# A change to a kernel

A Trainium2 kernel in Tile for eight cores. Each change is traced through the code before it is run; then its result is given, and at the end why.

## The inputs

From the reference program:

~~~python
kernel_name = 'mk_conv_preact_d1_conv_nhwc128_34a615'
_drawn_inputs = setup_float32
def setup_float32(seed: int = 0):
    np.random.seed(seed)
    _w = jnp.asarray
    def _rec_inputs():
        import jax
        import jax.numpy as jnp
        _gk = jax.random.key(0)
        x = -1.904e-05 + 0.9999 * jax.random.normal(jax.random.fold_in(_gk, 1), (8, 200, 288, 128), jnp.float32)
        return x
    x = _rec_inputs()
    def _L0_conv_setup():
        import jax, jax.numpy as jnp
        import numpy as np
        B, N, L, D, K = (8, 200, 288, 128, 128)
        key = jax.random.key(0)
        ks = jax.random.split(key, 6)
        s = 1.0 / np.sqrt(D)
        return {'X': jax.random.normal(ks[0], (B, N, L, D), dtype=jnp.float32), 'pattern': jax.random.normal(ks[1], (K, D), dtype=jnp.float32), 'Wq': jax.random.normal(ks[2], (D, D), dtype=jnp.float32) * s, 'bq': jax.random.normal(ks[3], (D,), dtype=jnp.float32) * s, 'Wk': jax.random.normal(ks[4], (D, D), dtype=jnp.float32) * s, 'bk': jax.random.normal(ks[5], (D,), dtype=jnp.float32) * s}
    _L0_conv_all = _L0_conv_setup()
    _L0_conv_in = {k: v for k, v in _L0_conv_all.items() if k in ('pattern', 'Wq', 'bq', 'Wk', 'bk', )}
    del _L0_conv_all
    return {
        "x": x,
        "L0_conv_pattern": _L0_conv_in["pattern"],
        "L0_conv_Wq": _L0_conv_in["Wq"],
        "L0_conv_bq": _L0_conv_in["bq"],
        "L0_conv_Wk": _L0_conv_in["Wk"],
        "L0_conv_bk": _L0_conv_in["bk"],
    }
def setup_float32(seed=0):
    import zlib
    import numpy as np
    out = dict(_drawn_inputs(seed))
    spreads = {}
    factors = {'L0_conv_bq': 4.64, 'L0_conv_bk': 8.0}
    for name, (base, spread) in spreads.items():
        noise = np.random.default_rng([zlib.crc32(name.encode()), seed]).standard_normal(out[name].shape)
        drawn = base * np.exp(spread * noise) if base else spread * noise
        out[name] = jnp.asarray(drawn.astype(out[name].dtype))
    for name, factor in factors.items():
        out[name] = (out[name] * factor).astype(out[name].dtype)
    return out
def setup_inputs():
    return {k: jnp.asarray(v).astype(jnp.bfloat16) for k, v in setup_float32(0).items()}
~~~

## The kernel

This version passes the check below.

~~~python
import concourse.bass as bass
from concourse import mybir
from concourse.masks import make_identity
from concourse.libnrt import (
    PhysicalAddress,
    get_dma_mask_from_physical,
    logical_to_physical_core_id,
)
BF = mybir.dt.bfloat16
F32 = mybir.dt.float32
ACTF = mybir.ActivationFunctionType
ALU = mybir.AluOpType
AX = mybir.AxisListType
CORES = 8
ALL = [list(range(CORES))]
B, TOK, D, K = 8, 57600, 128, 128
LOC = TOK // CORES
NT = LOC // 128
MAIN = CORES * NT * 128
NG = 32
EPS = 1e-5
CH = [8] * 7
NOSYNC = mybir.DependencyInfo(mybir.DependencyClass.NoSync, mybir.DependencyReason.DATA)
SYNC = mybir.DependencyInfo(mybir.DependencyClass.Sync, mybir.DependencyReason.DATA)
def input_shard_spec():
    return {}
def _route(arm, to_rank):
    rank = arm.logical % CORES
    dst = logical_to_physical_core_id(arm.logical - rank + to_rank, arm.node_id_4, trn_type="TRN2")
    pa = PhysicalAddress.from_phys(dst, node_id=arm.node_id_4)
    return dict(
        pid=pa.pnc,
        routing_id=pa.rid,
        dma_engine_mask=get_dma_mask_from_physical(arm.pa.phys, dst),
    )
def _lanes_from(arm, to_rank):
    return bin(_route(arm, to_rank)["dma_engine_mask"]).count("1")
def _lanes_into(arm, from_rank):
    rank = arm.logical % CORES
    src = logical_to_physical_core_id(arm.logical - rank + from_rank, arm.node_id_4, trn_type="TRN2")
    return bin(get_dma_mask_from_physical(src, arm.pa.phys)).count("1")
def kernel(tc, ins, outs):
    nc = tc.nc
    out = outs[0].rearrange("b h w d -> b (h w) d")
    xin = ins["x"].rearrange("b h w d -> b (h w) d")
    pid = nc.sync.partition_id()
    is0 = pid == 0
    not0 = pid != 0
    is1 = pid == 1
    base = nc.sync.snap(pid * (NT * 128))
    from contextlib import ExitStack
    with ExitStack() as es:
        const = es.enter_context(tc.sbuf_pool(name="const", bufs=1))
        xpool = es.enter_context(tc.sbuf_pool(name="xpool", bufs=5))
        spool = es.enter_context(tc.sbuf_pool(name="spool", bufs=3))
        work = es.enter_context(tc.sbuf_pool(name="work", bufs=4))
        lpool = es.enter_context(tc.sbuf_pool(name="land", bufs=5))
        small = es.enter_context(tc.sbuf_pool(name="small", bufs=2))
        ps1 = es.enter_context(tc.psum_pool(name="ps1", bufs=1))
        ps2 = es.enter_context(tc.psum_pool(name="ps2", bufs=2))
        class InOrder:
            def __init__(self, engine):
                self.engine = engine
            def __getattr__(self, name):
                verb = getattr(self.engine, name)
                return lambda *args, **kwargs: tc.keep_in_program_order(verb(*args, **kwargs))
        PE, ACT, DVE = InOrder(nc.tensor), InOrder(nc.scalar), InOrder(nc.vector)
        misc = ps1.tile([128, 512], F32, name="misc")
        nmp_of = [misc[:, 64 * (i + 1) : 64 * (i + 2)].bitcast(BF) for i in range(2)]
        z_of = [misc[:, 8 * i : 8 * i + 4] for i in range(2)]
        gms = ps1.tile([128, 512], F32, name="gm")
        gm_of = [gms[:, 256 * i : 256 * i + 129] for i in range(2)]
        pr, px = misc[:, 256 : 256 + 2 * NG], misc[:, 384:386]
        with tc.collective(replica_groups=ALL, shared_outs=[], sems=24, stream="ring") as cc:
            cc.wait_entry_barrier(synchronizes=[])
        x_tiles, stats, gathered, sums, mines = {}, {}, {}, {}, {}
        pushes = []
        def load(s, t0, t1, step, after=None):
            if t0 == 0:
                x_tiles[s] = xpool.tile([128, NT, D], BF, name="x")
            src = xin[s, bass.ds(base, NT * 128), :].rearrange("(p t) d -> p t d", p=128)
            for q in range(t0, t1, step):
                t = slice(q, min(q + step, t1))
                one = nc.sync.dma_start(out=x_tiles[s][:, t], in_=src[:, t])
                if after is not None:
                    tc.add_manual_dep(one.ins, after.ins.name, SYNC, reason="load order")
        def load_piece(s, p):
            if p == 0:
                x_tiles[s] = xpool.tile([128, NT, D], BF, name="x")
            t = slice(8 * p, 8 * p + 8)
            src = xin[s, bass.ds(base, NT * 128), :].rearrange("(p t) d -> p t d", p=128)
            nc.sync.dma_start(out=x_tiles[s][:, t], in_=src[:, t], cond=not0)
            stage = spool.tile([128, 8, D], BF, name="stage")
            src0 = xin[s, 0 : NT * 128, :].rearrange("(p t) d -> p t d", p=128)
            nc.sync.dma_start(out=stage[:], in_=src0[:, t], cond=is1)
            pushes.append((x_tiles[s][:, t], stage))
        nc.scalar.preload_act_table_set("natural_log_exp_and_others")
        xl = const.tile([128, 2, D], BF, name="xl")
        nc.sync.dma_start(
            out=xl[:], in_=xin[bass.ds(pid, 1), MAIN:TOK, :].rearrange("s (p t) d -> p (s t) d", p=128)
        )
        load(0, 0, 48, 16)
        load(0, 48, NT, 8)
        wq = const.tile([128, 128], BF, name="wq")
        wk = const.tile([128, 128], BF, name="wk")
        pat = const.tile([128, 128], BF, name="pat")
        bqb = const.tile([128, 1], BF, name="bqb")
        bkb = const.tile([128, 1], BF, name="bkb")
        nc.scalar.dma_start(out=wk[:], in_=ins["L0_conv_Wk"][:, :])
        nc.scalar.dma_start(out=pat[:], in_=ins["L0_conv_pattern"][:, :])
        nc.scalar.dma_start(out=wq[:], in_=ins["L0_conv_Wq"][:, :])
        nc.scalar.dma_start(out=bqb[:], in_=ins["L0_conv_bq"][:].rearrange("(d o) -> d o", o=1))
        nc.scalar.dma_start(out=bkb[:], in_=ins["L0_conv_bk"][:].rearrange("(d o) -> d o", o=1))
        load(1, 0, 35, 14)
        ones = const.tile([128, 128], BF, name="ones")
        DVE.memset(ones[:], 1.0)
        ident = const.tile([128, 128], BF, name="ident")
        make_identity(nc, ident[:])
        ident32 = const.tile([128, 128], F32, name="ident32")
        DVE.tensor_copy(out=ident32[:], in_=ident[:])
        signs = const.tile([CORES, 2], F32, name="signs")
        DVE.memset(signs[:, 0:1], -1.0)
        DVE.memset(signs[:, 1:2], 1.0)
        eps = const.tile([128, 1], F32, name="eps")
        DVE.memset(eps[:], EPS)
        gmat = const.tile([128, NG], F32, name="gmat")
        DVE.tensor_reduce(
            out=gmat[:], in_=ident32[:].rearrange("p (g c) -> p g c", c=4), axis=AX.X, op=ALU.add
        )
        DVE.tensor_scalar(gmat[:], gmat[:], 1.0 / (TOK * 4), None, op0=ALU.mult)
        own = const.tile([128, B], F32, name="own")
        DVE.memset(own[:], 0.0)
        vpid = nc.vector.partition_id()
        DVE.memset(own[:, bass.ds(vpid, 1)], 1.0)
        stl = const.tile([128, 2], F32, name="stl")
        DVE.memset(stl[:], 0.0)
        sel = const.tile([128, 4, 128], BF, name="sel")
        nmx = []
        for i in range(3):
            t = const.tile([128, 128], BF, name=f"nmx{i}")
            DVE.memset(t[:], 0.0)
            nmx.append(t)
        def square(gm, tile, start, stop):
            PE.matmul(gm[:, 0:128], lhsT=tile, rhs=tile, start=start, stop=stop, skip_group_check=True)
            PE.matmul(gm[:, 128:129], lhsT=tile, rhs=ones[:, 0:1], start=False, stop=stop, skip_group_check=True)
        def gram(s, t0, t1):
            for j in range(t0, t1):
                square(gm_of[s % 2], x_tiles[s][:, j, :], j == 0, j == NT - 1)
        def sums_in(gm):
            v = small.tile([128, 2], F32, name="v")
            dg = small.tile([128, 128], F32, name="dg")
            DVE.tensor_copy(out=v[:, 0:1], in_=gm[:, 128:129])
            DVE.tensor_tensor(out=dg[:], in0=gm[:, 0:128], in1=ident32[:], op=ALU.mult)
            DVE.tensor_reduce(out=v[:, 1:2], in_=dg[:], axis=AX.X, op=ALU.add)
            return v
        def by_group(v):
            for c in range(2):
                PE.matmul(pr[0:1, c * NG : (c + 1) * NG], lhsT=v[:, c : c + 1], rhs=gmat[:], start=True, stop=True)
        def sums_out(s):
            by_group(sums.pop(s))
            mine = small.tile([1, 2 * D], F32, name="mine")
            sums[-1] = DVE.scalar_tensor_tensor(
                out=mine[:].rearrange("p (g c) -> p g c", c=4),
                in0=lmine[:].unsqueeze(2).to_broadcast([1, 2 * NG, 4]),
                scalar=own[0:1, s : s + 1],
                in1=pr[0:1, 0 : 2 * NG].unsqueeze(2).to_broadcast([1, 2 * NG, 4]),
                op0=ALU.mult,
                op1=ALU.add,
            )
            mines[s] = mine
        def share(s, behind=False):
            every = small.tile([CORES, 2 * D], F32, name="every")
            past = [i for i in nc.cur_bb.bb.instructions if i.engine == mybir.EngineType.Pool][-1]
            with tc.collective(replica_groups=ALL, shared_outs=[every[:]], sems=1, stream="stats") as cc:
                if behind:
                    tc.add_manual_dep(cc.barrier_signals[0], past.name, NOSYNC, reason="behind the sends")
                inc = cc.remote_dma_broadcast_einops(
                    every[:], mines.pop(s)[:], remote_sem=cc.sems[0], repeat="R p f -> S (R p) f"
                )
                cc.wait_inc(cc.sems[0], inc, acquire=[every[:]])
                gathered[s] = every
                return cc.last_trigger
        def finish_stats(s):
            every = gathered.pop(s)
            for c in range(2):
                PE.matmul(px[:, c : c + 1], lhsT=every[:, c * D : (c + 1) * D], rhs=signs[:, c : c + 1], start=True, stop=True)
            yield
            st = const.tile([128, 2], F32, name=f"st{s}")
            m = small.tile([128, 2], F32, name="m")
            var = small.tile([128, 1], F32, name="var")
            DVE.tensor_copy(out=m[:], in_=px)
            DVE.scalar_tensor_tensor(
                out=var[:], in0=m[:, 0:1], scalar=m[:, 0:1], in1=m[:, 1:2], op0=ALU.mult, op1=ALU.subtract
            )
            DVE.tensor_scalar(var[:], var[:], -1.0, 0.0, op0=ALU.mult, op1=ALU.max)
            ACT.activation(out=var[:], in_=var[:], func=ACTF.Ln, bias=eps[:, 0:1])
            ACT.activation(out=st[:, 0:1], in_=var[:], func=ACTF.Exp, scale=-0.5)
            ACT.activation(out=st[:, 1:2], in_=st[:, 0:1], func=ACTF.Identity, scale=m[:, 0:1])
            stats[s] = st
            yield
            DVE.scalar_tensor_tensor(
                out=stl[:], in0=st[:], scalar=own[:, s : s + 1], in1=stl[:], op0=ALU.mult, op1=ALU.add
            )
        pcount = [0]
        def stage_transpose(g):
            n, x = g["n"], g["x"]
            xT = ps1.tile([128, 4, 128], BF, name="xT")
            for i in range(n):
                PE.transpose(xT[:, i, :], x[:, g["j0"] + i, :], ident[:])
            g["xT"] = xT
        def stage_norm(g):
            n, xT, st = g["n"], g["xT"], g["st"]()
            g["xh"] = xh = work.tile([128, 4, 128], BF, name="xh")
            ACT.activation(out=xh[:, 0:n], in_=xT[:, 0:n], func=ACTF.Identity, bias=st[:, 1:2], scale=st[:, 0:1])
        def stage_max(g):
            n, xh = g["n"], g["xh"]
            L = ps2.tile([128, 4, 128], F32, name="L")
            PE.matmul(
                L[:, 0:n], lhsT=ones[:], rhs=c2[:, 0 : n * 128], start=True, stop=False, skip_group_check=True
            )
            for i in range(n):
                PE.matmul(
                    L[:, i], lhsT=xh[:, i], rhs=a0[:], start=False, stop=i == n - 1, skip_group_check=True
                )
            nm = nmx[g["idx"] % 3]
            DVE.tensor_reduce(out=nm[:, 0:n], in_=L[:, 0:n], axis=AX.X, op=ALU.max, negate=True)
        def stage_exp(g, work_between):
            n, xh, nm = g["n"], g["xh"], nmx[g["idx"] % 3]
            nmp = nmp_of[g["idx"] % 2]
            PE.transpose(nmp, nm[:], ident[:])
            nmT = work.tile([128, 128], BF, name="nmT")
            ACT.copy(out=nmT[:], in_=nmp)
            LT = ps1.tile([128, 4, 128], F32, name="LT")
            PE.matmul(LT[:, 0:n], lhsT=a0[:], rhs=xh[:, 0:n], start=True, stop=False, skip_group_check=True)
            work_between()
            for i in range(n):
                PE.matmul(
                    LT[:, i], lhsT=sel[:, i, :], rhs=nmT[:], start=False, stop=i == n - 1, skip_group_check=True
                )
            g["wT"] = wT = work.tile([128, 4, 128], BF, name="wT")
            ACT.activation(out=wT[:, 0:n], in_=LT[:, 0:n], func=ACTF.Exp, bias=c0[:, 0:1])
        def stage_out(g):
            n, wT, x, res = g["n"], g["wT"], g["x"], g["res"]
            O = ps2.tile([128, 4, 128], F32, name="O")
            Z = z_of[g["idx"] % 2]
            for i in range(n):
                PE.matmul(O[:, i], lhsT=wT[:, i], rhs=pat[:], start=True, stop=True)
                PE.matmul(Z[:, i : i + 1], lhsT=wT[:, i], rhs=ones[:, 0:1], start=True, stop=True)
            rz = work.tile([128, 4], F32, name="rz")
            DVE.reciprocal(out=rz[:, 0:n], in_=Z[:, 0:n])
            for i in range(n):
                DVE.scalar_tensor_tensor(
                    out=res[:, g["r0"] + i], in0=O[:, i], scalar=rz[:, i : i + 1], in1=x[:, g["j0"] + i],
                    op0=ALU.mult, op1=ALU.add,
                )
        def send(res, n, store, push=False, last=False):
            land = lpool.tile([128, CORES - 1, n, 128], BF, name="land")
            shared = [land[:]]
            if push:
                xn, stage = pushes.pop(0)
                shared.append(xn)
            stream = pcount[0] % 3
            pcount[0] += 1
            with tc.collective(
                replica_groups=ALL, shared_outs=shared, sems=3 if push else 2, stream=stream, alternate_barrier_sems=True,
            ) as cc:
                for arm in tc.SwitchCoreId([mybir.EngineType.Pool]):
                    rank = arm.logical % CORES
                    if rank == 0:
                        got = [land[:]]
                        cc.wait_entry_barrier(synchronizes=[land[:]])
                        total = 16 * (CORES - 1)
                        if push:
                            total += _lanes_into(arm, 1)
                            got.append(xn)
                        cc.wait_inc(cc.sems[0], total, acquire=got)
                    else:
                        arrive, sent = cc.sems[0:2]
                        route, lanes = _route(arm, 0), _lanes_from(arm, 0)
                        parts = 16 // lanes
                        for q in range(parts):
                            t = slice(q * n // parts, (q + 1) * n // parts)
                            cc.remote_dma(land[:, rank - 1, t], res[:, t], remote_sem=arrive, local_sem=sent, **route)
                        cc.wait_inc(sent, 16, acquire_for_writing=[res[:, 0:n]], block_collective=last)
                        if rank == 1 and push:
                            cc.remote_dma(xn, stage[:], remote_sem=arrive, local_sem=cc.sems[2], **route)
                            cc.wait_inc(cc.sems[2], lanes, acquire_for_writing=[stage[:]], block_collective=last)
            store(res, land)
        def store_main(s, t0, n):
            view = out[s, 0:MAIN, :].rearrange("(r p t) d -> p r t d", r=CORES, p=128)
            def go(res, land):
                nc.sync.dma_start(out=view[:, 0, t0 : t0 + n, :], in_=res[:, 0:n], cond=is0, cond_hint=True)
                nc.sync.dma_start(out=view[:, 1:CORES, t0 : t0 + n, :], in_=land[:], cond=is0, cond_hint=True)
            return go
        def store_left(res, land):
            tail = out[:, MAIN:TOK, :].rearrange("s (p t) d -> p s t d", p=128)
            nc.sync.dma_start(out=tail[:, 0], in_=res[:, 0:2], cond=is0, cond_hint=True)
            nc.sync.dma_start(out=tail[:, 1:CORES], in_=land[:], cond=is0, cond_hint=True)
        def warm(n):
            t = ps2.tile([128, 4, 128], F32, name="O")
            for i in range(n):
                PE.matmul(t[:, 0], lhsT=ones[:], rhs=ones[:], start=True, stop=True)
        warm(34)
        wkT = const.tile([128, 128], F32, name="wkT")
        patT = const.tile([128, 128], F32, name="patT")
        wq32 = const.tile([128, 128], F32, name="wq32")
        pkT = const.tile([128, 128], F32, name="pkT")
        a0 = const.tile([128, 128], BF, name="a0")
        bq32 = const.tile([128, 128], F32, name="bq32")
        bk32 = const.tile([128, 1], F32, name="bk32")
        c0 = const.tile([128, 1], F32, name="c0")
        c2 = const.tile([128, 512], BF, name="c2")
        isq = 1.0 / float(D) ** 0.5
        tp = ps1.tile([128, 4, 128], BF, name="xT")
        for i, (src, dst) in enumerate(((wk, wkT), (pat, patT))):
            PE.transpose(tp[:, i, :], src[:], ident[:])
            DVE.tensor_copy(out=dst[:], in_=tp[:, i, :])
        DVE.tensor_copy(out=bk32[:], in_=bkb[:])
        warm(6)
        gml = ps1.tile([128, 4, 128], F32, name="LT")[:].rearrange("p t k -> p (t k)")
        for t in range(2):
            square(gml, xl[:, t, :], t == 0, t == 1)
        warm(4)
        pk = ps2.tile([128, 4, 128], F32, name="L")
        PE.matmul(pk[:, 0, :], lhsT=wkT[:], rhs=patT[:], start=True, stop=True)
        DVE.tensor_scalar(pkT[:], pk[:, 0, :], bk32[:, 0:1], isq, op0=ALU.add, op1=ALU.mult)
        DVE.tensor_copy(out=wq32[:], in_=wq[:])
        DVE.tensor_copy(out=bq32[:], in_=bqb[:, 0:1].to_broadcast([128, 128]))
        vl = sums_in(gml)
        gram(0, 0, 10)
        pa0 = ps2.tile([128, 4, 128], F32, name="L")
        PE.matmul(pa0[:, 0, :], lhsT=wq32[:], rhs=pkT[:], start=True, stop=True)
        DVE.tensor_copy(out=a0[:], in_=pa0[:, 0, :])
        pc0 = ps2.tile([128, 4, 128], F32, name="L")
        PE.matmul(pc0[:, 0, :], lhsT=pkT[:], rhs=bq32[:], start=True, stop=True)
        DVE.tensor_copy(out=c0[:], in_=pc0[:, 0, 0:1])
        pc2 = ps2.tile([128, 4, 128], F32, name="O")
        PE.matmul(pc2[:, 0, :], lhsT=bq32[:], rhs=pkT[:], start=True, stop=True)
        by_group(vl)
        lmine = const.tile([1, 2 * NG], F32, name="lmine")
        DVE.tensor_copy(out=lmine[:], in_=pr[0:1, 0 : 2 * NG])
        chi = const.tile([128, 128], BF, name="chi")
        clo = const.tile([128, 128], F32, name="clo")
        crow = const.tile([128, 128], F32, name="crow")
        DVE.tensor_copy(out=chi[:], in_=pc2[:, 0, :])
        DVE.tensor_tensor(out=clo[:], in0=pc2[:, 0, :], in1=chi[:], op=ALU.subtract)
        DVE.tensor_scalar(clo[:], clo[:], ident32[:, 1:2], None, op0=ALU.mult)
        DVE.scalar_tensor_tensor(
            out=crow[:], in0=chi[:], scalar=ident32[:, 0:1], in1=clo[:], op0=ALU.mult, op1=ALU.add
        )
        DVE.tensor_copy(
            out=c2[:].rearrange("p (r k) -> p r k", r=4), in_=crow[:].unsqueeze(1).to_broadcast([128, 4, 128])
        )
        for i in range(4):
            DVE.tensor_copy(out=sel[:, i, :], in_=ident[:, i : i + 1].to_broadcast([128, 128]))
        gram(0, 10, NT)
        sums[0] = sums_in(gm_of[0])
        sums_out(0)
        share(0)
        trigger = sums.pop(-1)
        load(1, 35, NT, 11, after=trigger)
        load(2, 0, 32, 16, after=trigger)
        groups = []
        first = []
        for s in range(B):
            t0 = 0
            first.append(len(groups))
            sizes = [8] * 7
            if s == 0:
                sizes = [2, 2, 4, 4, 4] + [8] * 5
            if s == B - 1:
                sizes = [8] * 6 + [4, 4]
            for k, n in enumerate(sizes):
                if s == B - 1 and k == 1:
                    groups.append(dict(x=xl, st=lambda: stl, j0=0, n=2, r0=0, send=dict(n=2, store=store_left)))
                for g in range(0, n, 4):
                    groups.append(dict(s=s, st=lambda s=s: stats[s], j0=t0 + g, n=min(4, n - g), r0=g))
                groups[-1]["send"] = dict(n=n, store=store_main(s, t0, n))
                t0 += n
        pieces = [(4 + p, 2, 4 + p) for p in range(3)]
        pieces += [(8 + 2 * p, 3 + p // 7, p % 7) for p in range(35)]
        rides = [i + 2 for i, _, _ in pieces]
        for i, g in enumerate(groups):
            g["idx"] = i
            if "send" in g:
                g["send"]["last"] = i >= len(groups) - 17
                if "s" in g and rides and i + 3 >= rides[0]:
                    g["send"]["push"] = True
                    rides.pop(0)
        assert not rides
        def fill():
            yield
            yield
            done = None
            for s in range(2, B):
                of = 13
                for q in range(of):
                    if done is not None:
                        sums_out(done)
                        done = None
                    gram(s, NT * q // of, NT * (q + 1) // of)
                    if q == of - 1:
                        sums[s] = sums_in(gm_of[s % 2])
                        done = s
                    yield
            sums_out(done)
        filler = fill()
        def advance(stage, i, work_between=lambda: next(filler, None)):
            if not 0 <= i < len(groups):
                return
            g = groups[i]
            if stage == 0:
                if "s" in g:
                    g["x"] = x_tiles[g["s"]]
                stage_transpose(g)
            elif stage == 1:
                stage_max(g)
            elif stage == 2:
                stage_exp(g, work_between)
            else:
                if g["r0"] == 0:
                    g["res"] = work.tile([128, 8, 128], BF, name="res")
                else:
                    g["res"] = groups[i - 1]["res"]
                stage_out(g)
                if "send" in g:
                    send(g["res"], **g["send"])
        def norm(i):
            if 0 <= i < len(groups):
                stage_norm(groups[i])
        advance(0, 0)
        gram(1, 0, 12)
        warm(12)
        steps = finish_stats(0)
        next(steps)
        next(steps)
        norm(0)
        gram(1, 12, 28)
        warm(8)
        advance(1, 0)
        advance(0, 1)
        norm(1)
        gram(1, 28, 35)
        advance(2, 0, lambda: gram(1, 35, 40))
        advance(1, 1)
        advance(0, 2)
        norm(2)
        gram(1, 40, 45)
        advance(3, 0)
        advance(2, 1, lambda: gram(1, 45, 50))
        advance(1, 2)
        advance(0, 3)
        norm(3)
        gram(1, 50, NT)
        sums[1] = sums_in(gm_of[1])
        advance(3, 1)
        for _ in steps:
            pass
        for i in range(4, len(groups) + 3):
            for at, s, p in pieces:
                if i == at:
                    load_piece(s, p)
            advance(0, i)
            norm(i)
            advance(1, i - 1)
            advance(2, i - 2)
            if i == 4:
                sums_out(1)
            if i > 4:
                advance(3, i - 3)
            if i == 6:
                share(1, behind=True)
            for s in range(2, B):
                if i == 19 + 13 * (s - 2):
                    share(s, behind=True)
            for s in range(1, B):
                if i == first[s] - 4:
                    steps = finish_stats(s)
                if first[s] - 4 <= i <= first[s] - 2:
                    next(steps, None)
~~~

## The check

Each version is built for the chip and then run in the instruction-level simulator with its race detector on. The run must end, and the outputs must be finite and agree with the reference within bounds. A version can fail by a data race, a semaphore race, a deadlock, NaN or inf, wrong values, a read of memory that it has not written, or a refusal by the build. The simulator fills memory that was never written with NaN and refuses most reads of bytes that still belong to an earlier tile. Tile gives a tile its slot at its first write; tiles of one tag take their slots in the order in which the code first writes them, while other ready work may be reordered; a deadlock over slots is found when the kernel is built. The race detector takes semaphore waits and drains, with what follows from them, as order. Queue order serves between TensorE's matmuls and transposes, except in the row-tile case below; on another engine it does not order a compute instruction's write after an earlier compute instruction's read, whatever the distance. It also counts as data races, when nothing orders them, two engines on one PSUM bank and 32-partition quadrant, reads included; two matmuls from different row tiles of one tiling mode into one bank and quadrant; and two Pool instructions in which different Q7 cores both read or both write the same 16 partitions, the cores being counted from each operand's start partition. A wait on an engine's compute instruction covers its earlier compute instructions. Most reads of SBUF or PSUM bytes last written under another tensor's name are refused, padding included.

## Change 1, to the kernel above

~~~diff
--- before.py
+++ after.py
@@ -300,7 +300,7 @@
             t = ps2.tile([128, 4, 128], F32, name="O")
             for i in range(n):
                 PE.matmul(t[:, 0], lhsT=ones[:], rhs=ones[:], start=True, stop=True)
-        warm(34)
+        warm(28)
         wkT = const.tile([128, 128], F32, name="wkT")
         patT = const.tile([128, 128], F32, name="patT")
         wq32 = const.tile([128, 128], F32, name="wq32")
@@ -327,6 +327,7 @@
         DVE.tensor_copy(out=wq32[:], in_=wq[:])
         DVE.tensor_copy(out=bq32[:], in_=bqb[:, 0:1].to_broadcast([128, 128]))
         vl = sums_in(gml)
+        warm(16)
         gram(0, 0, 10)
         pa0 = ps2.tile([128, 4, 128], F32, name="L")
         PE.matmul(pa0[:, 0, :], lhsT=wq32[:], rhs=pkT[:], start=True, stop=True)
@@ -377,8 +378,8 @@
                     groups.append(dict(s=s, st=lambda s=s: stats[s], j0=t0 + g, n=min(4, n - g), r0=g))
                 groups[-1]["send"] = dict(n=n, store=store_main(s, t0, n))
                 t0 += n
-        pieces = [(4 + p, 2, 4 + p) for p in range(3)]
-        pieces += [(8 + 2 * p, 3 + p // 7, p % 7) for p in range(35)]
+        pieces = [(5 + p, 2, 4 + p) for p in range(3)]
+        pieces += [(9 + 2 * p, 3 + p // 7, p % 7) for p in range(35)]
         rides = [i + 2 for i, _, _ in pieces]
         for i, g in enumerate(groups):
             g["idx"] = i
@@ -389,8 +390,6 @@
                     rides.pop(0)
         assert not rides
         def fill():
-            yield
-            yield
             done = None
             for s in range(2, B):
                 of = 13
@@ -441,22 +440,15 @@
         advance(0, 1)
         norm(1)
         gram(1, 28, 35)
-        advance(2, 0, lambda: gram(1, 35, 40))
-        advance(1, 1)
-        advance(0, 2)
-        norm(2)
-        gram(1, 40, 45)
-        advance(3, 0)
-        advance(2, 1, lambda: gram(1, 45, 50))
-        advance(1, 2)
-        advance(0, 3)
-        norm(3)
-        gram(1, 50, NT)
+        for k in range(3):
+            advance(2, k, lambda: advance(1, k + 1))
+            advance(0, k + 2)
+            norm(k + 2)
+            gram(1, 35 + 7 * k, 42 + 7 * k)
+            advance(3, k)
+            next(steps, None)
         sums[1] = sums_in(gm_of[1])
-        advance(3, 1)
-        for _ in steps:
-            pass
-        for i in range(4, len(groups) + 3):
+        for i in range(5, len(groups) + 3):
             for at, s, p in pieces:
                 if i == at:
                     load_piece(s, p)
@@ -464,9 +456,9 @@
             norm(i)
             advance(1, i - 1)
             advance(2, i - 2)
-            if i == 4:
+            if i == 5:
                 sums_out(1)
-            if i > 4:
+            if i > 5:
                 advance(3, i - 3)
             if i == 6:
                 share(1, behind=True)
~~~

### Trace

1. The diff, hunk by hunk.
 - `warm(34)` becomes `warm(28)`: PE only, tag `O` of `ps2`.
 - A new `warm(16)` after `sums_in(gml)`: one more tile of tag `O`.
 - `pieces` start at 5 and 9 instead of 4 and 8, so `rides` move by one. This touches `x` slots, `stage`, the push semaphores and which sends carry a push.
 - `fill` loses two leading yields: the bank of `gms` and reads of `x_tiles[2..7]`.
 - The unrolled prologue becomes a loop over `k`: tags `L`, `LT`, `xT`, `xh`, `res`, and gram(1) ranges.
 - The main loop starts at 5; `sums_out(1)` moves to i = 5; stage 3 runs for i > 5.

2. PSUM and the warm calls. `misc`, `gm`, `xT` and `LT` take one bank each; `L` and `O` take two each: eight banks, unchanged. The extra `O` tile is written only by PE and never read, and the following `pc2` takes the other or a released slot. Operands of `warm` are `ones`, memset earlier. Closed.

3. Does the new prologue run every stage once and in order? Before it: stage 0 for groups 0 and 1, norm 0 and 1, stage 1 for group 0.
 - k=0: stage 2 on 0, with stage 1 on 1 inside; then stage 0 and norm on 2; stage 3 on 0.
 - k=1: stage 2 on 1, stage 1 on 2; stage 0 and norm on 3; stage 3 on 1.
 - k=2: stage 2 on 2, stage 1 on 3; stage 0 and norm on 4; stage 3 on 2.
 - i=5: stage 0 and norm on 5, stage 1 on 4, stage 2 on 3, and no stage 3; i=6 takes stage 3 on 3.
 The lambda is called within its own trip, so `k` is current. Each `xh` is written by `norm` before stage 1 reads it, and at most three are live out of four. No group is skipped or doubled.

4. Does stage 1 inside stage 2 disturb `LT`'s open accumulation? The inserted matmuls write an `L` tile, another bank. The Trainium skill's PSUM page confines a clear by the first matmul to the bank and quadrants it writes, so `LT` keeps its bits. `nmx[(k+1) % 3]` differs from the `nmx[k % 3]` just transposed.

5. gram(1): 35–42, 42–49, 49–56, with NT = 7200 // 128 = 56; start at j=0 and stop at j=55 are both met. `gm_of[0]` and `gm_of[1]` share one bank, so would an earlier gram(2) clear open bits of gram(1)? The filler is reached only by the default `work_between`, first at i=5, after gram(1) ended and `sums_in(gm_of[1])` was written in the code. Closed by that line.

6. Statistics order. The first `next(steps, None)` does the `stl` update for sample 0; later ones return None. Filler call n now falls at i = 5 + n. `sums_out(s)` falls at i = 18 + 13(s−2), one before `share(s)` at 19 + 13(s−2); for s=7 that is 83 against 84. `sums_out(1)` at 5 precedes `share(1)` at 6. `mines` is always filled.

7. Which send carries which push? The test is `i + 3 >= rides[0]`, with rides 7, 8, 9, 11, 13, and so on. Sends of sample 0 sit at idx 0,1,2,3,4,6,8,10,12,14. idx 3 gives 6 < 7: none. idx 4 takes 7, idx 6 takes 8, idx 8 takes 9, idx 10 takes 11. From there sends sit on even idx through sample 6, and each pops one until `rides` is empty: late piece m (0 to 34) rides idx 10 + 2m, whose stage 3 runs at i = 13 + 2m. `load_piece` for it runs at i = 9 + 2m, so `pushes.pop(0)` always finds an entry.

8. Is each pushed piece written on core 0 before gram reads it? On core 0, `cond=not0` skips the direct load; its columns 8p to 8p+7 come only from rank 1's `cc.remote_dma(xn, stage[:], ...)`, awaited by `cc.wait_inc(cc.sems[0], total, acquire=got)` in that send.
 gram(s, q) runs at i = 5 + 13(s−2) + q, inside `advance(2, i - 2)`, which precedes `advance(3, i - 3)` in the same trip.
 - s=2: p=4,5,6 are pushed at i = 7, 9, 11; column 32 is first read at q=7 (range 30–34), i=12. Safe.
 - s=3 (m = p): p=2 is pushed at 17; column 16 is first read at q=3 (range 12–17), i = 18+3 = 21. Four trips of margin.
 - s=5 (m = 14+p): p=2 pushed at 13+32 = 45; read at 44+3 = 47. Two trips.
 - s=6: p=2 pushed at 59; read at 60. One trip.
 - s=7 (m = 28+p): p=2 is m=30, rides idx 70 (the last group of sample 4, which spans 57–70), pushed at i=73. gram(7, 12, 17) has n = 65+3 = 68, i=73.
 Margin nil: at i=73 `advance(2, 71)` reads column 16 first, then `advance(3, 70)` issues the send that fills it.

9. Neighbours at s=7. p=0 is pushed at 69, read at 70; p=1 at 71, read at 72: fine. p=3: push 75, q=5 reads at 75. p=4: 77 and 77. p=5: 79 and 79. p=6: 81 and 81. All five come out read before push. In the earlier version the push was at 67+2p and the read at 71+q, so p=2 gave 71 against 74; the pieces moved one trip later, the sends two, and the filler one earlier, the last two together three trips lost.

10. Does anything else order or supply those bytes on core 0? The tile is seen as written by the conditional DMA of `load_piece(7, 2)` at i = 69, so the read has a formal producer, but on core 0 that DMA moves nothing. The push, coming later in the code, can only be ordered after the read, not before it. `xpool` has five buffers, so `x_tiles[7]` takes a slot used earlier (x 2's in rotation), whose bytes on core 0 belong to an older tile. A PE read of them is refused. Were it not refused, sample 7's statistics would come from old data.

11. Forecast. Step 8 is fixed by program order and by PE being kept in it, so it occurs on every schedule on core 0. The remaining hunks close, and no space or cyclic wait was found. The run should stop at gram(7, 12, 17) on core 0, reading column 16 of `x_tiles[7]`, which still holds another tile's data. Wrong values would be the second choice.

Verdict before the run: it reads memory that it has not written, or goes out of bounds (chance of passing: 4 in 100).

### Result

The version read memory that it had not written, or went out of bounds.

~~~text
concourse.bass_interp.WorkerFailure: Worker process crashed during simulation: 1 (exit code 1)
Worker 1 raised RuntimeError: Attempt to read data for sbuf tensor x_49992 (id: 436) accessed memory that's potentially conflicting with
- x_420 (line 80, id: 45)
~~~

## Trying a fix

Steps 8 and 9 found this fault. The refused tensor x_49992 (id 436) is likely `x_tiles[7]`; x_420 (id 45, line 80, in `load`) is likely sample 2's tile. Group 3's unused send (6 < 7) delays every later push; `rides` one lower restores it.

~~~diff
--- before.py
+++ after.py
@@ -381,5 +381,5 @@
         pieces = [(5 + p, 2, 4 + p) for p in range(3)]
         pieces += [(9 + 2 * p, 3 + p // 7, p % 7) for p in range(35)]
-        rides = [i + 2 for i, _, _ in pieces]
+        rides = [i + 1 for i, _, _ in pieces]
         for i, g in enumerate(groups):
             g["idx"] = i
~~~

Pushes take groups 3, 4, 6, then 8 + 2m. Sample 7's pieces are sent at trips 67 to 79 in steps of two and first read at 70, 72, 73, 75, 77, 79, 81: at least two trips of margin. Each `load_piece` still precedes its send, the closest at trips 5 and 6. No buffer is added. The remaining risk is a race or slot cycle in the new prologue, hidden by the first stop. Chance of passing: 85 in 100.

The patched version passed the check.

The run confirms that moving the pushes ahead of the reads ends the refusal; the patched version was not run on a chip. It does not confirm the tensor pairing, which stays likely. The patch cures the fault without added buffers or waits. It gives up load-to-push distance: two trips for the pieces of samples 3 to 7, where the first kernel had three. One leading `yield` restored in `fill` is another place by the code, untested.

## Why change 1 failed

The deciding rule is the check's refusal of bytes that still belong to an earlier tile. Rank 0's `cc.wait_inc` here only declares the count, and of the accesses of `xn` it holds only those that come later in the code, so a read placed before the send has no wait on the push.

What protected these lines before the change was trip distance: the first kernel pushed sample 7's piece p at 67 + 2p and ran part q at 71 + q.

By the code a chip would also sum stale data into sample 7's statistics (not run).

The trace in hindsight. Step 8 decided it, and its table holds when recounted, as do step 9's ties. Step 10's slot reuse by rotation agrees with the message: the older tile's line is the allocation in `load`, which serves samples 0 to 2. The refusal and the pass of the patched version, which moves only the sends that carry the pushes, bear the steps out.

To carry over. When a change moves both a transfer that fills a buffer on one core and the work that reads it, tabulate trip numbers for each through the last sample, and compare code order inside a trip where they tie. A conditional load that is skipped on that core does not count as its producer.
